# A change to a kernel

A Trainium2 kernel in raw Bass. Each change is traced through the code before it is run; then its result is given, and at the end why.

## The kernel

This version passes the check below. Parts that the changes do not touch are left out, as marked.

~~~python
from collections import namedtuple
from contextlib import ExitStack
import concourse.bass as bass
from concourse import mybir
from concourse.alu_op_type import AluOpType as ALU
F32 = mybir.dt.float32
F32R = mybir.dt.float32r
ACT = mybir.ActivationFunctionType
AX = mybir.AxisListType
PART = 128
BANK = 512
EPS = 1e-5
# ... lines 13 to 28 left out
    def wait_ge(self, semaphore, value):
        if self.seen.get(semaphore.name, 0) < value:
            self.engine.wait_ge(semaphore, value)
            self.seen[semaphore.name] = value
def numbered(keys):
    return {key: i + 1 for i, key in enumerate(keys)}
def block_kernel(nc, x, ctx, Wq1, Wk1, Wv1, Wo1, bo1, Wq2, Wk2, Wv2, Wo2, bo2, Wp, bp, W2, b2,
                 g1, be1, g2, be2, g3, be3, out):
    B, N, DIM = x.shape
    M, CD = ctx.shape[1:]
    INNER = Wq1.shape[1]
    DH = 64
# ... lines 41 to 45 left out
    KT = DIM // PART
    PAIRS = HEADS // 2
    TILES = N // PART
    CHUNKS = N // BANK
    TPC = BANK // PART
    FT = FF // PART
    CREST = CD - PART
    NCH = B * CHUNKS
    GROUPS_B = PAIRS // 4
    GROUPS = B * GROUPS_B
    BC = PAIRS * CHUNKS
    NC = B * BC
    PRING = PAIRS + 1
    NT = B * TILES
    ROUNDS = NC * TILES
# ... lines 61 to 63 left out
    with stack:
        def sb(name, shape, dt=F32):
            return stack.enter_context(nc.sbuf_tensor(name, shape, dt))
        def ps(name, shape):
            return stack.enter_context(nc.psum_tensor(name, shape, F32))
        def overlay(*specs):
            with ExitStack() as scope:
# ... lines 71 to 76 stand in the diff
        xres = sb("xres", [PART, 2, TILES, DIM])
        hT = sb("hT", [PART, 2, KT, N], F32R)
        xn = sb("xn", [PART, TPC, DIM])
        stats = sb("stats", [PART, TILES, 6])
        mv1 = sb("mv1", [PART, TILES, 2])
        mv2 = sb("mv2", [PART, NT, 2])
        mv3 = sb("mv3", [PART, NT, 2])
        sd = sb("sd", [PART, NT])
        rs1 = sb("rs1", [PART, TILES])
        rs2 = sb("rs2", [PART, NT])
        rs3 = sb("rs3", [PART, NT])
        negmean = sb("negmean", [PART, TILES])
        nmax = sb("nmax", [PART, 2, TPC, CHUNKS])
        pick = sb("pick", [PART, PART], F32R)
        mask = sb("mask", [PART, TPC])
        ones = sb("ones", [PART, DH])
        (oT, pT, vT, acc, qk1, sums, inv, qk0, shift, maxima, raw_qk, wqk, raw_v, wv, wo1) = overlay(
# ... lines 94 to 158 left out
        xf = xres[:, :, :, :].rearrange("p a (c t) n -> p (a c) t n", t=TPC)
        SC = [ps(f"score{i}", [PART, 2 * BANK]) for i in range(2)]
        FS = ps("first_score", [PART, 2 * BANK])
        PX = ps("attn_project", [PART, 2 * BANK])
        banks = {"S0a": SC[0][:, 0:BANK], "S0b": SC[0][:, BANK:], "S1a": SC[1][:, 0:BANK],
                 "S1b": SC[1][:, BANK:], "T0": FS[:, 0:BANK], "T1": FS[:, BANK:], "PV": PX[:, 0:BANK], "PJ": PX[:, BANK:]}
# ... lines 165 to 174 left out
        ORDER = [0, B - 1, *range(1, B - 1)]
        FORDER = [(i + NCH // 2) % NCH for i in range(NCH)]
# ... lines 177 to 194 left out
        def rows_there(key):
            return ((s.ln_rows_a, TPC * rows_of_a[key]) if key in rows_of_a
                    else (s.ln_rows, TPC * rows_of_v[key]))
# ... lines 198 to 209 left out
        PASS_BANKS = (("T0", "T1"), ("PV", "PJ"))
        def next_part(C, n):
            return C, n // CHUNKS, n % CHUNKS
        def passed(C, t, half, head):
            return 2 * TILES * C + 2 * (CHUNKS * t + half) + head + 1
        def next_norm(b, c):
            return (1, CHUNKS * (b + 1) + c) if b + 1 < B else (2, c)
        def slot(C):
            P, c = divmod(C, CHUNKS)
            (b, n), D = divmod(C, BC), C // (4 * CHUNKS)
            jobs = [("max", C + 1, "T1")] if C + 1 < NC else []
            between = []
            if n - BC + 4 in range(CHUNKS if b + 1 < B else 1):
                between += [("ln", next_norm(b, n - BC + 4), k) for k in range(KT)]
            if b and n in (1, 2):
# ... lines 225 to 235 stand in the diff
        def _(e):
            need = Waits(e)
            free = dict.fromkeys(banks, ((s.const, 0),))
# ... lines 239 to 242 left out
            def turn_half(key, k, bank):
                need.wait_ge(*rows_there(key))
                need.wait_ge(s.const, 2)
# ... lines 246 to 257 left out
            def context_turn():
                for a in range(2):
                    for k, rows_k in ((0, PART), (1, CREST)):
                        bank = f"T{k}"
                        need.wait_ge(s.ctx_loaded, 16)
                        need.wait_ge(s.const, 2)
# ... lines 264 to 277 left out
                last.then_inc(s.ctx_product, 1)
                free[bank] = (ctx_there(n),)
# ... lines 280 to 286 stand in the diff
                            p = 4 * h + j
                            last = e.transpose(banks[bank][:, j * PART:(j + 1) * PART],
                                               wq2[:, k, p * PART:(p + 1) * PART], ident[:, :])
                        last.then_inc(s.wq2_turned, 1)
                        free[bank] = ((s.wq2T_in, 2 * k + h + 1),)
            def fold_keys(p):
                need.wait_ge(s.wq2T_in, 4)
                need.wait_ge(*ctx_there(p))
                bank_free(*fold_banks(p))
                for k in range(KT):
                    for head, bank in enumerate(fold_banks(p)):
                        r = slice(head * DH, (head + 1) * DH)
# ... lines 299 to 329 left out
            def project_v(D, jt, bank="PJ"):
                need.wait_ge(s.wv_split, 2 * (D + 1))
                normed((1, D // GROUPS_B * CHUNKS + jt // TPC))
                bank_free(bank)
                for i, (h, w) in enumerate(TERMS):
                    for k in range(KT):
                        last = e.matmul(banks[bank], hT[:, h, k, jt * PART:(jt + 1) * PART], wv[:, w, k, :],
                                        start=(i == k == 0), stop=(i == 2 and k == KT - 1))
                last.then_inc(s.v_projected, 1)
                free[bank] = ((s.v_copied, TILES * D + jt + 1),)
            def first_score(C, t, half, head):
                P, c = C // CHUNKS, C % CHUNKS
                bank = PASS_BANKS[head][half]
                need.wait_ge(s.split_hi, qk_of[P, 2 + c])
                need.wait_ge(s.split_hi, qk_of[P, half])
                bank_free(bank)
                q0, r = c * BANK + t * PART, slice(head * DH, (head + 1) * DH)
                for m, (w, h) in enumerate(FIRST):
                    last = e.matmul(banks[bank], qk[P % 2][r, w, q0:q0 + PART],
                                    qk[P % 2][r, 2 + h, half * BANK:(half + 1) * BANK],
                                    start=(m == 0), stop=(m == len(FIRST) - 1))
                last.then_inc(first_scored[head], 1)
                free[bank] = ((s.row_max, passed(C, t, half, head)),)
            def turn_max(C, bank):
                need.wait_ge(s.max_in, C + 1)
                need.wait_ge(s.const, 2)
# ... lines 356 to 358 left out
            def score(R, part, head):
# ... lines 360 to 371 left out
                else:
                    need.wait_ge(s.shift_in, C + 1)
                    need.wait_ge(s.const, 8)
# ... lines 375 to 391 left out
            def sum_keys(C, bank="PJ"):
                need.wait_ge(s.probs_added, (TILES - 1) * (C + 1))
                need.wait_ge(s.const, 5)
# ... lines 395 to 400 left out
            def out1(b, t, bank="PJ"):
                need.wait_ge(s.oT_scaled, BC * (b + 1) - (1 if t < TPC else 0))
                need.wait_ge(s.wo1_loaded, 16)
                bank_free(bank)
                for p in range(PAIRS):
                    last = e.matmul(banks[bank][:, 0:DIM], oT[:, (PAIRS * b + p) % PRING, t * PART:(t + 1) * PART],
                                    wo1[:, p, :], start=(p == 0), stop=(p == PAIRS - 1))
                last.then_inc(s.out1_product, 1)
                free[bank] = ((s.x1_added, TILES * b + t + 1),)
# ... lines 410 to 480 left out
            def ffn_down(c, j):
# ... lines 482 to 486 left out
                for i, (o, h) in enumerate(TERMS):
# ... lines 488 to 491 left out
                free[bank] = ((s.y_added, TPC * c + j + 1),)
# ... lines 493 to 500 left out
            for u, bank in zip((0, 2, 1, 3), CTX_BANKS):
# ... lines 502 to 511 stand in the diff
            for C in range(NC):
                for jt in range(TILES):
                    for part in range(len(TERMS) + 1):
                        for head in range(2):
                            score(TILES * C + jt, part, head)
                    if C + 1 < NC:
                        for head in range(2):
                            first_score(*next_part(C + 1, jt), head)
                if C == NC - 1:
                    sum_keys(C - 1, "T0")
                for jt in range(TILES):
                    attend(TILES * C + jt)
                if 0 < C < NC - 1:
                    sum_keys(C - 1, "T0")
                whole_array(slot(C))
            for i in range(NT + 3):
# ... lines 528 to 533 left out
                if i % TPC in (2, 3) and i // TPC + 1 < NCH:
                    turn_half((2, i // TPC + 1), i % TPC - 2, ("PJ", "PV")[i % 2])
# ... lines 536 to 542 stand in the diff
                    turn_norm((3, 0), ("S0a", "S0b"))
            for c in range(NCH + 1):
                for f in range(FT):
                    if c < NCH:
                        ffn_up(c, f)
                    if f == 5 and c + 1 < NCH:
# ... lines 549 to 552 left out
        def _(e):
            need = Waits(e)
            def ln_stats(src, mv_of, key):
                n, slot = stat_of[key], key[1] % TILES
                need.wait_ge(s.ln_agg, n - TILES if n > TILES else 0)
                e.bn_stats(stats[:, slot, :], src).then_inc(s.ln_stats, 1)
                need.wait_ge(s.ln_stats, n)
                e.bn_aggr(mv_of, stats[:, slot, :]).then_inc(s.ln_agg, 1)
            def stats1(b, t):
                need.wait_ge(x_loaded[b % 2], 16 * (b // 2 + 1))
                ln_stats(xres[:, b % 2, t, :], mv1[:, t, :], (1, TILES * b + t))
            def ln_inverse(rs, root):
                need.wait_ge(s.ln_root, root_of[root])
                e.reciprocal(rs, sd[:, 0:rs.shape[-1]]).then_inc(s.ln_rstd, 1)
# ... lines 567 to 575 left out
            def norm1(i):
                t0 = i * TPC
                ln_rows((1, i), root_of[1, 0], lambda j: xres[:, 0, t0 + j, :], mv1[:, t0:t0 + TPC], rs1[:, t0:t0 + TPC])
            def norm2(i, slots):
                t0 = TILES * ORDER[i // CHUNKS] + TPC * (i % CHUNKS)
                need.wait_ge(xf_loaded[i % 4], 16 * xf_loads(i))
                ln_rows((2, i), root2[i], lambda j: xf[:, i % 4, j, :], mv2[:, t0:t0 + TPC], rs2[:, t0:t0 + TPC], slots)
            def norm3(i, slots=range(TPC)):
                t0 = TPC * FORDER[i]
                need.wait_ge(xf_loaded[i % 4], 16 * xf_loads(NCH + i))
                ln_rows((3, i), root_of[3, int(t0 >= NT - TILES)], lambda j: xf[:, i % 4, j, :], mv3[:, t0:t0 + TPC],
                        rs3[:, t0:t0 + TPC], slots)
            def turn_half(key, k, bank):
                hi, lo = (hT[:, w, k, key[1] % 2 * BANK:(key[1] % 2 + 1) * BANK] for w in range(2))
                need.wait_ge(s.hT_hi, turned_by(key, k))
                if (key, k) in full_v:
                    need.wait_ge(s.cols_loaded, 96)
                    which = key[0] - 1
                    e.tensor_scalar(banks[bank], banks[bank], cols[:, 2 * which, k:k + 1],
                                    cols[:, 2 * which + 1, k:k + 1], ALU.mult, ALU.add).then_inc(s.hT_full_v, 1)
# ... lines 596 to 634 left out
            def row_max(C, t, half, head):
                need.wait_ge(first_scored[head], TILES * C + CHUNKS * t + half + 1)
                need.wait_ge(s.max_in, C)
                e.tensor_reduce(nmax[:, head, t, half:half + 1], banks[PASS_BANKS[head][half]], AX.X, ALU.max,
                                negate=True).then_inc(s.row_max, 1)
            def gather_max(C):
                need.wait_ge(s.row_max, passed(C, TPC - 1, CHUNKS - 1, 1))
                need.wait_ge(s.max_turned, C)
                need.wait_ge(s.const, 8)
                e.tensor_reduce(maxima[:, :].rearrange("p (h n) -> p h n", h=2)[:, :, 0:TPC], nmax[:, :, :, :], AX.X,
                                ALU.min).then_inc(s.max_in, 1)
            def make_shift(C, bank):
                need.wait_ge(s.max_turned, C + 1)
                need.wait_ge(s.mask_made, 1)
                need.wait_ge(s.scored, 2 * TILES * C)
# ... lines 650 to 659 stand in the diff
                e.tensor_tensor(xres[:, b % 2, t, :], banks[bank][:, 0:DIM], xres[:, b % 2, t, :], ALU.add
                                ).then_inc(s.x1_added, 1)
                need.wait_ge(s.x1_added, TILES * b + t + 1)
                ln_stats(xres[:, b % 2, t, :], mv2[:, TILES * b + t, :], (2, TILES * b + t))
            def whole_array(jobs):
                for job in jobs:
                    if job[0] == "qk":
                        split_qk(*job[1:])
                    elif job[0] == "out1":
                        out1(*job[1:])
                    elif job[0] == "max":
                        make_shift(*job[1:])
                    elif job[0] == "ln":
                        turn_half(*job[1:])
            def split_keys(k, half):
                hi, lo = (keys_hl[0][:, w, k, half * BANK:(half + 1) * BANK] for w in range(2))
                need.wait_ge(s.keys2_hi, k + 1)
                last = e.tensor_tensor(lo, lo.bitcast(F32), hi.bitcast(F32), ALU.subtract)
                if half:
                    last.then_inc(s.keys2_lo_v, 1)
            def soften2(i):
                P3 = probs[i % 3][:, :].rearrange("p (h m) -> p h m", h=HEADS)
                need.wait_ge(s.exp2, i + 1)
                e.tensor_reduce(lsum2[:, i % 2, HA:], P3[:, HA:], AX.X, ALU.add).then_inc(s.soft_sum, 1)
                need.wait_ge(s.soft_sum, i + 1)
                need.wait_ge(s.scaled2, max(i - 1, 0))
                e.reciprocal(rsum2[:, i % 2, :], lsum2[:, i % 2, :]).then_inc(s.soft_inverse, 1)
            def exponential2(i):
# ... lines 688 to 699 left out
                need.wait_ge(s.max_turned, NC)
                e.tensor_tensor(P3[:, HB:], s3[:, HB:], nm[:, HB:].unsqueeze(2).to_broadcast([PART, HB, M]), ALU.add
                                ).then_inc(s.soft_sub, 1)
            def turn2(i):
                need.wait_ge(s.attended, ROUNDS)
                need.wait_ge(s.summed, NC)
                need.wait_ge(s.out2_product, max(i - 2, 0))
                for half in range(2):
                    hi, lo = (part[:, 4 * half:4 * half + 4, :].rearrange("p j n -> p (j n)") for part in turned[i % 3])
                    need.wait_ge(s.p2T_a, 2 * i + half + 1)
                    e.tensor_tensor(lo, banks[f"T{half}"], hi.bitcast(F32), ALU.subtract).then_inc(s.p2T_v, 1)
# ... lines 711 to 714 left out
                e.tensor_tensor(rows_of, banks[("PJ", "PV")[i % 2]][:, 0:DIM], rows_of, ALU.add
                                ).then_inc(s.x2_added, 1)
                need.wait_ge(s.x2_added, i + 1)
                ln_stats(rows_of, mv3[:, i, :], (3, i))
            def ffn_up(c, f):
# ... lines 720 to 724 left out
                e.scalar_tensor_tensor(u_full[:, i % 3, :], banks[("S0b", "S1b")[f % 2]], bp_col[:, f:f + 1],
                                       gate[:, i % 4, :], ALU.add, ALU.mult).then_inc(s.gated, 1)
# ... lines 727 to 731 left out
            def ffn_down(c, j):
                need.wait_ge(s.down_product, TPC * c + j + 1)
                need.wait_ge(s.bias3_added, c + 1)
                e.tensor_tensor(xf[:, c % 4, j, :], banks[("PV", "PJ")[j % 2]][:, 0:DIM], xf[:, c % 4, j, :],
                                ALU.add).then_inc(s.y_added, 1)
            e.memset(wkv2[CREST:PART, :, 1, :], 0.0).then_inc(s.padded, 1)
            e.memset(ctxT[CREST:PART, 1, :, :], 0.0).then_inc(s.padded, 1)
# ... lines 739 to 750 stand in the diff
                split_qk(0, u, bank)
            for n in range(PAIRS // 2 * (B // 2)):
                fold_values(n)
            for i in range(TILES):
                for head in range(2):
                    row_max(*next_part(0, i), head)
            gather_max(0)
            make_shift(0, "T1")
            split_qk(1, 0, "S1a")
            split_qk(1, 2, "S1b")
            for C in range(NC):
                b, n = divmod(C, BC)
                if C + 1 < NC:
                    for i in range(TILES):
# ... lines 765 to 772 stand in the diff
                if n == BC - 6:
                    if b + 1 < B:
                        ln_inverse(rs1[:, :], (1, b + 1))
                        negate_means(mv1[:, :, 0], b + 1)
                    else:
# ... lines 778 to 786 stand in the diff
                if 0 <= i - 1 < NT:
                    soften2(i - 1)
# ... lines 789 to 792 left out
                if i < NT:
                    exponential2(i)
# ... lines 795 to 803 stand in the diff
                    norm2(c, range(TPC))
                elif i % TPC in (0, 1) and 2 * CHUNKS <= i // TPC + 1 < NCH:
                    norm2(i // TPC + 1, (2 * (i % TPC), 2 * (i % TPC) + 1))
                if i == NT - 4:
                    ln_inverse(rs3[:, 0:NT - TILES], (3, 0))
                if i in (NT - 2, NT - 1):
                    norm3(0, (2 * (i - NT + 2), 2 * (i - NT + 2) + 1))
                if i == NT:
                    turn_norm((3, 0), ("S0a", "S0b"))
            ln_inverse(rs3[:, NT - TILES:], (3, 1))
            for c in range(NCH + 1):
                for f in range(FT):
                    if c < NCH:
                        ffn_up(c, f)
                    if f == 3 and c + 1 < NCH:
# ... lines 819 to 824 left out
        def _(e):
            need = Waits(e)
            def ln_root(var, root, stat):
                need.wait_ge(s.ln_agg, stat_of[stat])
                need.wait_ge(s.const, 3)
                need.wait_ge(s.ln_rstd, root_of[root] - 1)
                e.activation(sd[:, 0:var.shape[-1]], var, ACT.Sqrt, bias=eps[:, 0:1]).then_inc(s.ln_root, 1)
# ... lines 832 to 843 left out
            def norm1(i):
                b, t0 = i // CHUNKS, i % CHUNKS * TPC
                norm_rows((1, i), lambda j: xres[:, b % 2, t0 + j, :], rs1, t0)
            def norm2(i):
                t0 = TPC * i
                need.wait_ge(xf_loaded[i % 4], 16 * xf_loads(i))
                norm_rows((2, i), lambda j: xf[:, i % 4, j, :], rs2, t0)
            def hT_free(key):
# ... lines 852 to 861 left out
                elif norm == 3 and i < CHUNKS:
                    need.wait_ge(s.scored2, 2 * TPC * (NCH - 1 + i))
                elif norm == 3:
                    need.wait_ge(s.up_product, 2 * FT * (i - 1))
            def turn_half(key, k, bank):
# ... lines 867 to 871 left out
                e.activation(hT[:, 0, k, c * BANK:(c + 1) * BANK], banks[bank], ACT.Identity, bias=b, scale=g
# ... lines 873 to 876 left out
            def turn_norm(key, through=("T0", "T1")):
                for k, bank in enumerate(through):
# ... lines 879 to 883 left out
            def turn_wq2():
                for k in range(KT):
# ... lines 886 to 892 stand in the diff
                e.activation(keys2[:, :, :, p * PART + DH:(p + 1) * PART],
                             banks[fold_banks(p)[1]].rearrange("p (k b m) -> p b k m", k=KT, b=B), ACT.Copy, scale=SCALE
# ... lines 895 to 901 left out
            def split_qk(P, u, bank="PJ"):
# ... lines 903 to 906 left out
                e.activation(qk[P % 2][:, 2 * kind, c * BANK:(c + 1) * BANK], banks[bank], ACT.Copy,
# ... lines 908 to 915 left out
            def exponential(R):
# ... lines 917 to 922 left out
                e.activation(pT[:, jt].rearrange("p h n -> p (h n)"), SC[R % 2][:, :], ACT.Exp
                             ).then_inc(s.exponential, 1)
            def write_oT(C):
# ... lines 926 to 929 left out
                    b = (P - PRING) // PAIRS
                    need.wait_ge(s.out1_product, TILES * b + TPC * (c + 1))
# ... lines 932 to 938 stand in the diff
                    if job[0] == "qk":
                        split_qk(*job[1:])
                    elif job[0] == "v":
                        copy_v(*job[1:])
                    elif job[0] == "ln":
                        turn_half(*job[1:])
            def split_keys(j, k):
                hi, lo = (keys_hl[j % 2][:, w, k, :] for w in range(2))
                need.wait_ge(s.keys2_loaded, 16 * (j + 1))
                e.copy(hi, lo.bitcast(F32)).then_inc(s.keys2_hi, 1)
            def split_values(j, half):
                hi, lo = (part[:, 4 * half:4 * half + 4, :] for part in values[j % 2])
# ... lines 951 to 954 left out
            def exponential2(i):
# ... lines 956 to 961 left out
                need.wait_ge(s.max_turned, NC)
# ... lines 963 to 968 left out
                e.activation(probs[i % 3][:, BANK:], probs[i % 3][:, BANK:], ACT.Exp).then_inc(s.exp2, 1)
            def turn2(i):
                need.wait_ge(s.out2_product, max(i - 2, 0))
                for half in range(2):
                    need.wait_ge(s.turned2, 2 * i + half + 1)
                    e.copy(turned[i % 3][0][:, 4 * half:4 * half + 4, :].rearrange("p j n -> p (j n)"),
                           banks[f"T{half}"]).then_inc(s.p2T_a, 1)
            def ffn_up(c, f):
# ... lines 977 to 981 left out
                e.activation(gate[:, i % 4, :], banks[("S0a", "S1a")[f % 2]], ACT.Gelu,
                             bias=bp_col[:, FT + f:FT + f + 1]).then_inc(s.gelu, 1)
# ... lines 984 to 992 stand in the diff
                for p in range(PAIRS // 2):
                    fold_keys(PAIRS // 2 * c + p)
            for u, bank in zip((0, 2, 1, 3), CTX_BANKS):
                split_qk(0, u, bank)
            for n in range(PAIRS // 2 * (B // 2)):
# ... lines 998 to 1003 stand in the diff
                b, n = divmod(C, BC)
                norm_chunk = norm1 if b + 1 < B else norm2
                for jt in range(TILES):
                    exponential(TILES * C + jt)
                if n == BC - 7 and b + 1 < B:
# ... lines 1009 to 1014 stand in the diff
                    for k in range(KT):
                        split_keys(0, k)
                if C == NC - 1:
                    copy_sums(C - 1, "T0")
                write_oT(C)
                if 0 < C < NC - 1:
                    copy_sums(C - 1, "T0")
                whole_array(slot(C))
            for i in range(NT + 3):
                if 0 <= i - 2 < NT:
                    turn2(i - 2)
                if i % TPC in (2, 3) and i // TPC + 1 < NCH:
                    turn_half((2, i // TPC + 1), i % TPC - 2, ("PJ", "PV")[i % 2])
# ... lines 1028 to 1050 left out
        def _(e):
# ... lines 1052 to 1068 left out
            def add_bias1(i):
                b, t0 = i // CHUNKS, i % CHUNKS * TPC
                for t in range(t0, t0 + TPC):
                    need.wait_ge(*rows_there((1, i)))
# ... lines 1073 to 1075 left out
            def add_bias2(i, slots):
                for j in slots:
                    need.wait_ge(*rows_there((2, i)))
                    e.tensor_tensor(xf[:, i % 4, j, :], xf[:, i % 4, j, :], rows[:, 1, :], ALU.add
                                    ).then_inc(s.bias_added, 1)
            def add_bias3(i):
                need.wait_ge(*rows_there((3, i)))
                need.wait_ge(s.rows_loaded, 48)
                e.tensor_tensor(xf[:, i % 4], xf[:, i % 4], rows[:, 2:3, :].to_broadcast([PART, TPC, DIM]), ALU.add
                                ).then_inc(s.bias3_added, 1)
            def add_probs(R):
# ... lines 1087 to 1089 left out
                if jt == 1:
                    need.wait_ge(s.summed, max(C - 1, 0))
                    e.tensor_tensor(total, pT[:, jt - 1], pT[:, jt], ALU.add).then_inc(s.probs_added, 1)
                else:
                    need.wait_ge(s.probs_added, (TILES - 1) * C + jt - 1)
# ... lines 1095 to 1101 stand in the diff
                P3 = probs[i % 3][:, :].rearrange("p (h m) -> p h m", h=HEADS)
                need.wait_ge(s.soft_inverse, i + 1)
                e.tensor_tensor(P3, P3, rsum2[:, i % 2, :].unsqueeze(2).to_broadcast([PART, HEADS, M]), ALU.mult
                                ).then_inc(s.scaled2, 1)
            def split_keys(j, k, half):
                hi, lo = (keys_hl[j % 2][:, w, k, half * BANK:(half + 1) * BANK] for w in range(2))
                need.wait_ge(s.keys2_hi, KT * j + k + 1)
                last = e.tensor_tensor(lo, lo.bitcast(F32), hi.bitcast(F32), ALU.subtract)
                if half:
                    last.then_inc(s.keys2_lo, 1)
            def split_values(j, half):
                hi, lo = (part[:, 4 * half:4 * half + 4, :] for part in values[j % 2])
                need.wait_ge(s.values2_hi, 2 * j + half + 1)
                e.tensor_tensor(lo, lo.bitcast(F32), hi.bitcast(F32), ALU.subtract).then_inc(s.values2_lo, 1)
            def split_ffn(n):
                q, f4 = n // 2, FT // 4
                need.wait_ge(s.wp_loaded, 16 * 8)
                need.wait_ge(s.w2_loaded, 16)
                if n % 2:
                    part = slice(q * f4, (q + 1) * f4)
# ... lines 1122 to 1127 stand in the diff
                            pattern=[[-1, PART]], channel_multiplier=1).then_inc(s.const, 1)
            e.memset(eps[:, :], EPS).then_inc(s.const, 1)
            e.memset(maxima[:, :], 0.0).then_inc(s.const, 1)
            e.memset(ones[:, :], 1.0).then_inc(s.const, 1)
            e.memset(pick[:, :].bitcast(F32), 0.0).then_inc(s.const, 1)
            need.wait_ge(s.const, 6)
            for r in (0, DH):
                e.memset(pick[r:r + TPC, :].bitcast(F32), 1.0).then_inc(s.const, 1)
# ... lines 1136 to 1141 stand in the diff
            for c in range(CHUNKS):
                add_bias1(c)
            for C in range(NC):
                (P, c), (b, n) = divmod(C, CHUNKS), divmod(C, BC)
# ... lines 1146 to 1151 left out
                if b + 1 < B and n in (BC - 4, BC - 2):
                    add_bias1(CHUNKS * (b + 1) + (n == BC - 2))
                for jt in range(1, TILES):
                    add_probs(TILES * C + jt)
                    if C == NC - 1 and jt in (2, 4):
                        scale_oT(C - 3 + jt // 2)
            for i in range(NT + 3):
                if i == 3:
                    scale_oT(NC - 1)
# ... lines 1161 to 1166 left out
                if i % TPC in (2, 3) and CHUNKS <= i // TPC + 1 < NCH:
                    add_bias2(i // TPC + 1, (2 * (i % TPC) - 4, 2 * (i % TPC) - 3))
# ... lines 1169 to 1176 stand in the diff
        def _(e):
            need = Waits(e)
            def load_x(b):
                e.dma_start(xres[:, b % 2], x[b].rearrange("(t p) d -> p t d", p=PART)).then_inc(x_loaded[b % 2], 16)
            def load_wqk(P):
                need.wait_ge(s.wqk_split, 2 * P)
                for i, w in enumerate((Wq1, Wk1)):
                    e.dma_start(raw_qk[:, i], w.rearrange("(k p) n -> p k n", p=PART)[:, :, weights_of(P)]
                                ).then_inc(s.wqk_loaded, 16)
            def load_wv(D):
                c = D % GROUPS_B * BANK
                need.wait_ge(s.wv_split, 2 * D)
                e.dma_start(raw_v[:, :, :], Wv1.rearrange("(k p) n -> p k n", p=PART)[:, :, c:c + BANK]
# ... lines 1190 to 1194 left out
            def load_values2(j):
# ... lines 1196 to 1198 left out
                for head in range(2):
                    e.dma_start(values[j % 2][1][head * DH:(head + 1) * DH, :, :].bitcast(F32),
                                values2_dram[half * M:(half + 1) * M, b2, :, head, :]).then_inc(s.values2_loaded, 16)
# ... lines 1202 to 1253 left out
            need.wait_ge(s.max_turned, NC)
            load_values2(0)
            need.wait_ge(s.attended, ROUNDS)
            need.wait_ge(s.probs_added, (TILES - 1) * NC)
# ... lines 1258 to 1266 left out
            for i in range(NCH // 2):
                need.wait_ge(s.x2_added, TPC * (i + 1))
                e.dma_start(x2_dram[i], xf[:, i % 4]).then_inc(s.x2_stored, 16)
# ... lines 1270 to 1275 left out
                need.wait_ge(s.x2_stored, 16 * (i + 1))
                need.wait_ge(s.ln_agg, stat_of[3, TPC * (i + 1) - 1])
# ... lines 1278 to 1286 stand in the diff
            need.wait_ge(s.keys2_stored, 16)
# ... lines 1288 to 1294 stand in the diff
    import numpy as np
    import concourse.bacc as bacc
# ... lines 1297 to 1309 left out
~~~

## The check

Each version is built for the chip and then run in the instruction-level simulator with its race detector on. The run must end, and the outputs must be finite and agree with the reference within bounds. A version can fail by a data race, a semaphore race, a deadlock, NaN or inf, wrong values, a read of memory that it has not written, or a refusal by the build. The simulator fills memory that was never written with NaN and refuses most reads of bytes that still belong to an earlier tile. The race detector takes semaphore waits and drains, with what follows from them, as order. Queue order serves between TensorE's matmuls and transposes, except in the row-tile case below; on another engine it does not order a compute instruction's write after an earlier compute instruction's read, whatever the distance. It also counts as data races, when nothing orders them, two engines on one PSUM bank and 32-partition quadrant, reads included; two matmuls from different row tiles of one tiling mode into one bank and quadrant; and two Pool instructions in which different Q7 cores both read or both write the same 16 partitions, the cores being counted from each operand's start partition. A wait on an engine's compute instruction covers its earlier compute instructions. Most reads of SBUF or PSUM bytes last written under another tensor's name are refused, padding included.

## Change 1, to the kernel above

~~~diff
--- before.py
+++ after.py
@@ -71,6 +71,7 @@
                 return [scope.enter_context(nc.sbuf_tensor(n, [PART, *shape], dt)) for n, shape, dt in specs]
         ident = sb("ident", [PART, PART])
         eps = sb("eps", [PART, 1])
+        fetched = sb("fetched", [PART, B + 2])
         cols = sb("cols", [PART, 6, KT])
         bp_col = sb("bp_col", [PART, 2 * FT])
         rows = sb("rows", [PART, 3, DIM])
@@ -225,11 +226,14 @@
                 between += [("out1", b - 1, TPC * (n - 1) + t) for t in range(TPC)]
             if C % (4 * CHUNKS) == 4 * CHUNKS - 1 and D + 1 < GROUPS:
                 between += [("v", D + 1, jt) for jt in range(TILES)]
-            jobs += [(*job, ("PV", "S0b", "S1a")[i % 3]) for i, job in enumerate(between)]
+            jobs += [(*job, (("PV", "T0") if job[0] == "ln" else ("PV", "S0b", "S1a"))[i % (2 if job[0] == "ln" else 3)])
+                     for i, job in enumerate(between)]
             after = P + 1 + c
             if after < B * PAIRS:
                 jobs += [("qk", after, 1 - c, "S1b"), ("qk", after, 3 - c, "PJ")]
             return jobs
+        def last_out1(i):
+            return ("PJ", "PV")[(i + (i == 2)) % 2]
         def v_slot(D, jt):
             return jt
         @block.tensor
@@ -280,7 +284,7 @@
             def turn_wq2():
                 for k in range(KT):
                     for h in range(PAIRS // 4):
-                        bank = f"T{(2 * k + h) % 2}"
+                        bank = ("PV", "PJ")[h]
                         need.wait_ge(s.wq2_loaded, 16)
                         bank_free(bank)
                         for j in range(4):
@@ -502,10 +506,12 @@
                 project_qk(0, u, bank)
             for n in range(PAIRS // 2 * (B // 2)):
                 fold_values(n)
-            for i in range(TILES):
-                for head in range(2):
-                    first_score(*next_part(0, i), head)
-                project_v(0, i, ("S0a", "S0b", "S1a", "S1b")[i % 4])
+            for i in range(0, TILES, 2):
+                for o in range(2):
+                    for head in range(2):
+                        first_score(*next_part(0, i + o), head)
+                for o in range(2):
+                    project_v(0, i + o, ("S0a", "S0b", "S1a", "S1b")[(i + o) % 4])
             turn_max(0, "T1")
             project_qk(1, 0, "S1a")
             project_qk(1, 2, "S1b")
@@ -536,7 +542,7 @@
                 if 3 <= i < NT:
                     out2(i - 3)
                 if i < TILES:
-                    out1(B - 1, i, ("PJ", "PV")[i % 2])
+                    out1(B - 1, i, last_out1(i))
                 if i == 1:
                     sum_keys(NC - 1, "T0")
                 if i == NT:
@@ -650,10 +656,11 @@
                 e.tensor_tensor(shift[:, :].rearrange("p (t n) -> p t n", t=TPC),
                                 banks[bank][:, 0:PART].unsqueeze(1).to_broadcast([PART, TPC, PART]),
                                 mask[:, :].unsqueeze(2).to_broadcast([PART, TPC, PART]), ALU.mult).then_inc(s.shift_in, 1)
-            def invert_sums(C):
+            def invert_sums(C, halves=(0, 1)):
+                part = slice(halves[0] * BANK // 2, (halves[-1] + 1) * BANK // 2)
                 need.wait_ge(s.sum_copied, C + 1)
                 need.wait_ge(s.oT_scaled, C)
-                e.reciprocal(inv[:, :], sums[:, :]).then_inc(s.sum_inverse, 1)
+                e.reciprocal(inv[:, part], sums[:, part]).then_inc(s.sum_inverse, len(halves))
             def out1(b, t, bank="PJ"):
                 need.wait_ge(s.out1_product, TILES * b + t + 1)
                 need.wait_ge(s.bias_added, bias_of[1, TILES * b + t])
@@ -739,12 +746,15 @@
             context_turn()
             for n in range(2 * PAIRS):
                 context_product(n)
-                if n >= PAIRS:
-                    stats1(0, n - PAIRS)
-            ln_inverse(rs1[:, :], (1, 0))
+                if 2 <= n < 2 + TILES:
+                    stats1(0, n - 2)
+                if n == TILES + 3:
+                    ln_inverse(rs1[:, :], (1, 0))
+                    norm1(0)
             for c in range(CHUNKS):
-                norm1(c)
                 turn_norm((1, c))
+                if c == 0:
+                    norm1(1)
                 for p in range(PAIRS // 2):
                     fold_keys(PAIRS // 2 * c + p)
             for u, bank in zip((0, 2, 1, 3), CTX_BANKS):
@@ -765,8 +775,13 @@
                         for head in range(2):
                             row_max(*next_part(C + 1, i), head)
                     gather_max(C + 1)
+                if C == NC - 1:
+                    split_keys(0, 1)
+                    split_keys(1, 0)
                 if C >= 2:
                     invert_sums(C - 2)
+                if C == NC - 2:
+                    split_keys(0, 0)
                 if b + 1 < B and 5 <= n < 5 + TILES // 2:
                     stats1(b + 1, 2 * (n - 5))
                     stats1(b + 1, 2 * (n - 5) + 1)
@@ -778,9 +793,7 @@
                         ln_inverse(rs2[:, 0:NT - TILES], (2, 0))
                         negate_means(mv2[:, TILES * ORDER[0]:TILES * (ORDER[0] + 1), 0], b + 1)
                 if C == NC - 1:
-                    for k in range(KT):
-                        split_keys(k, 0)
-                        split_keys(k, 1)
+                    split_keys(1, 1)
                     invert_sums(C - 1)
                 whole_array(slot(C))
             for i in range(NT + 3):
@@ -795,9 +808,9 @@
                 if 3 <= i < NT:
                     out2(i - 3)
                 if i < TILES:
-                    out1(B - 1, i, ("PJ", "PV")[i % 2])
-                if i == 2:
-                    invert_sums(NC - 1)
+                    out1(B - 1, i, last_out1(i))
+                if i in (1, 2):
+                    invert_sums(NC - 1, (i - 1,))
                 if i in (TPC + 1, 2 * TPC + 1):
                     c = i // TPC + 1
                     ln_inverse(rs2[:, NT - TILES + i - TPC - 1:NT - TILES + i - 1], (2, B - 3 + c))
@@ -886,7 +899,7 @@
                     for h in range(PAIRS // 4):
                         need.wait_ge(s.wq2_turned, 2 * k + h + 1)
                         e.copy(wq2T[:, 4 * h:4 * h + 4, k * PART:(k + 1) * PART],
-                               banks[f"T{(2 * k + h) % 2}"].rearrange("p (j n) -> p j n", j=4)).then_inc(s.wq2T_in, 1)
+                               banks[("PV", "PJ")[h]].rearrange("p (j n) -> p j n", j=4)).then_inc(s.wq2T_in, 1)
             def fold_keys(p):
                 need.wait_ge(s.keys2_product, p + 1)
                 need.wait_ge(s.ctx_product, 2 * PAIRS)
@@ -932,7 +945,7 @@
                 e.copy(oT[:, P % PRING, c * BANK:(c + 1) * BANK], banks["S0a" if C + 1 < NC else "PV"]).then_inc(s.oT_written, 1)
             def copy_sums(C, bank="PJ"):
                 need.wait_ge(s.summed, C + 1)
-                need.wait_ge(s.sum_inverse, C)
+                need.wait_ge(s.sum_inverse, 2 * C)
                 e.copy(sums[:, :], banks[bank]).then_inc(s.sum_copied, 1)
             def whole_array(jobs):
                 for job in jobs:
@@ -984,9 +997,14 @@
                 need.wait_ge(s.gated, i + 1)
                 need.wait_ge(s.down_product, TPC * (c - 1) if c >= 2 else 0)
                 e.copy(uT[c % 2][:, 0, f, :], u_full[:, i % 3, :]).then_inc(s.u_hi, 1)
+            def fetch_table(function, n):
+                need.wait_ge(s.const, 3)
+                e.activation(fetched[:, n:n + 1], eps[:, 0:1], function)
+            fetch_table(ACT.Sqrt, 0)
             for n in range(2 * PAIRS):
                 context_product(n)
-            ln_root(mv1[:, :, 1], (1, 0), (1, TILES - 1))
+                if n == TILES + 1:
+                    ln_root(mv1[:, :, 1], (1, 0), (1, TILES - 1))
             turn_wq2()
             for c in range(CHUNKS):
                 turn_norm((1, c))
@@ -998,6 +1016,8 @@
                 fold_values(n)
             for i in range(TILES):
                 copy_v(0, i, ("S0a", "S0b", "S1a", "S1b")[i % 4])
+                if i == 1:
+                    fetch_table(ACT.Exp, 1)
             split_qk(1, 0, "S1a")
             split_qk(1, 2, "S1b")
             for C in range(NC):
@@ -1009,6 +1029,8 @@
                     ln_root(mv1[:, :, 1], (1, b + 1), (1, TILES * (b + 2) - 1))
                 if n == BC - 7 and b + 1 == B:
                     ln_root(mv2[:, 0:NT - TILES, 1], (2, 0), (2, NT - TILES - 1))
+                if n == BC - 7:
+                    fetch_table(ACT.Exp, 2 + b)
                 if n in (BC - 5, BC - 3):
                     norm_chunk(next_norm(b, int(n == BC - 3))[1])
                 if C == NC - 2:
@@ -1095,7 +1117,7 @@
                     e.tensor_tensor(total, total, pT[:, jt], ALU.add).then_inc(s.probs_added, 1)
             def scale_oT(C):
                 there = oT[:, C // CHUNKS % PRING, C % CHUNKS * BANK:(C % CHUNKS + 1) * BANK]
-                need.wait_ge(s.sum_inverse, C + 1)
+                need.wait_ge(s.sum_inverse, 2 * (C + 1))
                 need.wait_ge(s.oT_written, C + 1)
                 e.tensor_tensor(there, there, inv[:, :], ALU.mult).then_inc(s.oT_scaled, 1)
             def scale2(i):
@@ -1122,6 +1144,7 @@
                     split_weights(w2_in[:, 1, part], w2[:, 0, part], w2[:, 1, part], s.ffn_split, n)
                 else:
                     split_weights(wp_in[q][:, 1], wp[q][:, 0], wp[q][:, 1], s.ffn_split, n)
+            FFN_SPLITS = [i for i in range(TILES + 6, NT) if i % TILES in (6, 7, 0)]
             e.memset(ident[:, :], 0.0).then_inc(s.const, 1)
             need.wait_ge(s.const, 1)
             e.affine_select(out=ident[:, :], in_=ident[:, :], compare_op=ALU.not_equal, fill=1.0, base=0,
@@ -1136,6 +1159,7 @@
             need.wait_ge(s.const, 8)
             e.tensor_tensor(mask[:, :], ident[:, 0:TPC], ident[:, DH:DH + TPC], ALU.add).then_inc(s.mask_made, 1)
             need.wait_ge(s.const, 8)
+            need.wait_ge(*rows_there((1, 0)))
             split_wqk(0)
             split_wv(0)
             split_wqk(1)
@@ -1169,8 +1193,8 @@
                 if i % TILES in (4, 5) and i // TILES + 1 < B:
                     split_keys(i // TILES + 1, i % TILES - 4, 0)
                     split_keys(i // TILES + 1, i % TILES - 4, 1)
-                if i >= TILES + 4 and i % 2 == 0 and i // 2 - TILES // 2 - 2 < 8:
-                    split_ffn(i // 2 - TILES // 2 - 2)
+                if i in FFN_SPLITS:
+                    split_ffn(FFN_SPLITS.index(i))
             for c in range(NCH):
                 add_bias3(c)
         @block.sync
@@ -1278,9 +1302,11 @@
                 load_x1(i + NCH // 2)
             for i in range(NCH):
                 b, t0 = ORDER[FORDER[i] // CHUNKS], FORDER[i] % CHUNKS * TPC
-                need.wait_ge(s.y_added, TPC * (i + 1))
-                e.dma_start(out[b, t0 * PART:(t0 + TPC) * PART, :].rearrange("(t p) d -> p t d", p=PART),
-                            xf[:, i % 4]).then_inc(s.y_stored, 16)
+                pieces = [slice(0, TPC)] if i + 1 < NCH else [slice(j, j + 1) for j in range(TPC)]
+                for part in pieces:
+                    need.wait_ge(s.y_added, TPC * i + part.stop)
+                    e.dma_start(out[b, (t0 + part.start) * PART:(t0 + part.stop) * PART, :].rearrange(
+                        "(t p) d -> p t d", p=PART), xf[:, i % 4, part]).then_inc(s.y_stored, 16)
                 if i + 4 < NCH:
                     need.wait_ge(s.y_stored, 16 * (i + 1))
                     e.dma_start(xf[:, i % 4], x2_dram[FORDER[i + 4]]).then_inc(xf_loaded[i % 4], 16)
@@ -1288,7 +1314,7 @@
             need.wait_ge(s.values2_stored, 16)
             need.wait_ge(s.x1_stored, 16 * (B - 1))
             need.wait_ge(s.x2_stored, 16 * NCH // 2)
-            need.wait_ge(s.y_stored, 16 * NCH)
+            need.wait_ge(s.y_stored, 16 * (NCH + TPC - 1))
 _NAMES = ["x", "ctx_768"] + ["L0_xattn_" + n for n in (
     "Wq1 Wk1 Wv1 Wo1 bo1 Wq2 Wk2 Wv2 Wo2 bo2 Wp bp W2 b2 g1 be1 g2 be2 g3 be3").split()]
 def kernel(**inputs):
~~~

### Trace

1. The diff in order:
 - `fetched` [PART, B + 2] is a new SBUF tensor.
 - `slot` puts ln turns on PV, T0 instead of PV, S0b. `last_out1` picks PJ/PV for the tail `out1`.
 - `turn_wq2` moves from T0/T1 to PV/PJ, on TensorE and ScalarE.
 - The prelude pairs `first_score` and `project_v`.
 - `invert_sums` takes halves; `sum_inverse` counts two per C.
 - VectorE start-up moves `stats1`, `ln_inverse`, `norm1`; ScalarE moves `ln_root`.
 - VectorE `split_keys` spreads over C = NC-2 and NC-1.
 - ScalarE gains `fetch_table`.
 - Pool waits on rows before `split_wqk(0)`, and `FFN_SPLITS` re-times `split_ffn`.
 - The last output DMA splits in four; the final `y_stored` wait changes.

2. Sizes. The printed views fit PAIRS 8, TILES 8, CHUNKS 2, TPC 4, KT 2 and B 4. Hence BC 16, NC 64, NT 32, NCH 8. `HEADS` and the input shapes are in left-out lines, so these are inferred.

3. `fetched`: columns 0, 1 and 2 + b (2..5) are written, six in all, and none is read. It reads `eps`, the third `const` increment, behind `need.wait_ge(s.const, 3)`. The operands are SBUF [128,1] with an ordinary ACTIVATE. The tensor is 24 bytes per partition. A Sqrt or Exp fetched early changes no data. Closed.

4. ln banks. ln jobs occur at n = 12, 13 (n = 12 only for the last b). `out1` jobs are at n = 1, 2 and `v` at n = 7, 15, so a ln list is never mixed: i = 0, 1 gives PV, T0. Could T0 still hold live data? At C = 12 TensorE runs `sum_keys(11, "T0")`, then `whole_array`. ScalarE runs `copy_sums(11, "T0")` before its `whole_array`, so the T0 turn's bank wait can be met. The bodies of `bank_free` and the turn are left out, but `free[bank]` is the scheme for every bank. The next T0 user is `first_score(C + 2, 0)` during C + 1, issued after ScalarE and VectorE reach the ln job. `make_shift` uses T1, another bank. No cycle.

5. `last_out1`: i = 0 PJ, 1 PV, 2 PV, 3 PV, 4 PJ, 5 PV, 6 PJ, 7 PV. TensorE and VectorE call the same function. At i = 2 TensorE turns on PJ, then runs `out1` on PV, whose previous user `out1(1)` is released by `x1_added` from VectorE's i = 1. At i = 3 the turn on PV needs `out1(2)` added, done in VectorE's i = 2. At C = 63 `write_oT` reads PV, but `out1` also waits `oT_scaled`, behind `oT_written`. Holds.

6. `turn_wq2`: the old name was `T{(2k+h)%2}` = T{h}; the new is PV for h = 0, PJ for h = 1, on both sides. k = 1 reuses a bank after `wq2T_in`. Could a context product on PV be stuck behind it? ScalarE copies only after all 16 products, and the old k = 1 reuse needed such a copy, so TensorE's turn already had to follow the products. Tail-side reuse is tracked by `free`. Nothing found.

7. Prelude pairs. i = 0: T0, PV; i = 1: T1, PJ; then V on S0a, S0b. i = 2 reuses T0 after `row_max`. VectorE runs only `row_max` there in unchanged order and needs no ScalarE copy. ScalarE's `copy_v` order is unchanged. Each semaphore's increment order is kept.

8. `sum_inverse`. Full call: `slice(0, 512)`, increment 2. Tail: i = 1 writes 0:256, i = 2 writes 256:512, one each. After C inversions the value is 2C, matching `copy_sums`; `scale_oT(63)` waits 128, both halves. Is an increment of 2 allowed on compute? The Trainium skill's overview says compute semaphores go by 1, DMA by 16; that contrast does not show that a compute value of 2 is refused, so a small doubt stays. Any waiter in left-out lines is unseen.

9. Does inverting at i = 1 hang? It needs `sum_copied` = 64. TensorE issues `sum_keys(63, "T0")` at i = 1. The ScalarE copy is left out, but ScalarE's `turn2(0)` heads i = 2 and needs data turned through T0, which cannot be reused before that copy. The passing order therefore has the copy by ScalarE's i = 1. VectorE has already issued `exponential2(1)` and `out1(…, 1)` when it blocks. `oT_scaled` ≥ 63 comes from Pool's jt = 4 at C = 63. No cycle.

10. Start-up. VectorE does stats t = n - 2 for n = 2..9. ScalarE's `ln_root` follows its product 9 and needs statistics 8, which VectorE makes in its own trip n = 9; neither needs product 10. At n = 11 VectorE inverts and runs `norm1(0)`. `norm1(1)` overwrites `xn` after VectorE's `turn_norm((1, 0))`, whose `hT_hi` waits follow the turns that read `xn`. Statistic and root order are unchanged. The body of `ln_rows` is left out.

11. Pool waits `rows_there((1, 0))`. That chain is x load, stats, Sqrt, reciprocal, rows; it needs `const` 3, already issued, and no weight split on printed lines. The sync order of `load_x(0)` against `load_wqk(1)`, which waits `wqk_split` 2, is left out.

12. `split_keys`. C = 62: (0,0); C = 63: (0,1) incrementing to 1, (1,0), then (1,1) incrementing to 2. A count of k + 1 covers both halves. At C = 62 VectorE waits for ScalarE's `keys2_hi` 1, which follows exponentials of C = 62; their shift was made in slot 61, and `row_max(63)` is already issued. `shift(63)` comes later but only C = 63 uses it. Does the keys load wait on that? Its position is left out; ScalarE already blocks there.

13. `FFN_SPLITS` = 14, 15, 16, 22, 23, 24, 30, 31: eight entries, n = 0..7. None comes earlier than its old trip (12, 14, 16, 18, 20, 22, 24, 26), so targets are no less free. The last comes before the i = 32 trip, and `ffn_split` still counts in order.

14. Output: i = 0..6 add 16 each, i = 7 adds 64, total 176 = 16 × 11. Piece j waits `y_added` 28 + j + 1, and the slice is [128, 1, DIM] on both sides. Waits for i < 4 have only i + 1 DMAs issued, so 16(i + 1) means all landed.

15. Weighing: no fault follows from printed lines. The riskiest new access is the early half reciprocal of `sums` at i = 1, closed by `need.wait_ge(s.sum_copied, C + 1)`, with `scale_oT` closed by `2 * (C + 1)`. Residual risk is the unseen sync order and unseen `sum_inverse` waiters. The forecast is a pass.

Verdict before the run: it passes the check (chance of passing: 82 in 100).

### Result

The version passed the check.

## Why change 1 passed

A near version failed with a data race:

~~~text
RaceCondition: Single-core race (core 0)
WRITE(stats) without proper synchronization with prior op READ(stats) which is DVE instruction #209, but this WRITE is only synchronized with DVE instructions through #207.
Prior Instruction I-14147 : DVE TensorTensor wait:S[sum_copied]>=4 out=[dt.float32@stats_set:[[48, 64], [1, 6]]] in=[dt.float32@stats_set:[[48, 64], [1, 6]], dt.float32@stats_set+3072:[[48, 64], [1, 6]]] op=AluOpType.add 
Current Instruction I-14152 : DVE BNStats wait:S[ln_agg]>=1 out=[dt.float32@stats_set:[[48, 128], [1, 6]]] in=[dt.float32@xres_set+2048:[[4096, 128], [1, 256]]]  update:S[ln_stats]++1
~~~

From that version to this one (the hunks that bear on the fault; 20 others are left out):

~~~diff
--- before.py
+++ after.py
@@ -651,9 +657,9 @@
                                 banks[bank][:, 0:PART].unsqueeze(1).to_broadcast([PART, TPC, PART]),
                                 mask[:, :].unsqueeze(2).to_broadcast([PART, TPC, PART]), ALU.mult).then_inc(s.shift_in, 1)
-            def invert_sums(C):
+            def invert_sums(C, halves=(0, 1)):
+                part = slice(halves[0] * BANK // 2, (halves[-1] + 1) * BANK // 2)
                 need.wait_ge(s.sum_copied, C + 1)
-                e.tensor_tensor(stats[0:DH, 0, :], stats[0:DH, 0, :], stats[DH:PART, 0, :], ALU.add)
                 need.wait_ge(s.oT_scaled, C)
-                e.reciprocal(inv[:, :], sums[:, :]).then_inc(s.sum_inverse, 1)
+                e.reciprocal(inv[:, part], sums[:, part]).then_inc(s.sum_inverse, len(halves))
             def out1(b, t, bank="PJ"):
                 need.wait_ge(s.out1_product, TILES * b + t + 1)
~~~

The slots of `stats` are reused by later row statistics, and this is where order could most easily break. In the version that passed, the printed lines touch `stats` only in `ln_stats`. The slot is rewritten by `e.bn_stats(stats[:, slot, :], src)` after `need.wait_ge(s.ln_agg, n - TILES if n > TILES else 0)`, and for the rewrite in the message, n = 9, that count covers the slot's last reader, `bn_aggr`.

The near version's `invert_sums` has one more access: `e.tensor_tensor(stats[0:DH, 0, :], stats[0:DH, 0, :], stats[DH:PART, 0, :], ALU.add)`, with no increment. The message names it by `wait:S[sum_copied]>=4`, which is `invert_sums(3)` at C = 5. In the same trip `stats1(1, 0)` rewrites slot 0. Its n is 9, hence `wait:S[ln_agg]>=1`, and its input starts at `xres_set+2048`. That wait covers only the first `bn_aggr`, in the start-up. With all its waits the write is ordered only after "DVE instructions through #207", while the read is #209.

The deciding rule is in the check's text and the message: on VectorE, queue order does not order a write after an earlier read. The VectorE page likewise says that its pipeline flush is no data-visibility fence, though its measured case is read-after-write. The line is absent here, so at the rewrite with n = 9 `ln_agg` covers the slot's last reader. The new two-step `sum_inverse` count also agrees: 2 per C, waits of `2 * C` and `2 * (C + 1)`.

The trace in hindsight. One closure in step 5 is false: for t < TPC `out1` waits only for `oT_scaled` 63, which follows `oT_written` 63, so it does not cover `write_oT(63)` and its read of PV. The order there must come from the bank's `free` entry, whose line for `attend` is left out. The pass rests on many closures rather than one; steps 8 and 10 lie nearest the near version's fault. Step 8 balances `sum_inverse` (128 for C = 63), and step 10 follows the moved `stats1`, but it says "Statistic and root order are unchanged" without quoting the `ln_agg` wait that guards the reuse of `stats`. The result settles, for the build and simulator, the doubts about an increment of 2, unseen `sum_inverse` waiters and the sync order in step 11. It settles nothing about the chip. Steps 2, 4, 9, 10, 11 and 12 lean on left-out lines or inferred shapes; the message's offsets agree with TILES 8 in step 2.

To carry over. When a change adds a read of a reused VectorE scratch buffer, or moves its statistics, check that the wait before the next write to that slot counts an increment on the last read or on a later compute instruction of the same engine, or, where both are on VectorE, that an explicit drain stands between.
